# A change to a kernel

A Trainium2 kernel in raw Bass. Each change is traced through the code before it is run; then its result is given, and at the end why.

## The inputs

From the reference program:

~~~python
kernel_name = 'mk_gps_d1_gnn_r8_370fe0'
~~~

The reference program's inputs, by name, type and shape:

~~~text
x: float32 [6250, 256]
src: int32 [106250]
dst: int32 [106250]
L0_gnn_W1: float32 [256, 512]
L0_gnn_attn_l1: float32 [8, 64]
L0_gnn_attn_r1: float32 [8, 64]
L0_gnn_W2: float32 [512, 256]
L0_gnn_attn_l2: float32 [1, 256]
L0_gnn_attn_r2: float32 [1, 256]
L0_mix_Wq: float32 [256, 256]
L0_mix_Wkv: float32 [512, 256]
L0_mix_Wproj: float32 [256, 256]
L0_mix_bproj: float32 [256]
L0_ffn_Wr: float32 [256, 8]
L0_ffn_br: float32 [8]
L0_ffn_W1: float32 [8, 256, 256]
L0_ffn_b1: float32 [8, 256]
L0_ffn_g1: float32 [8, 256]
L0_ffn_be1: float32 [8, 256]
L0_ffn_m1: float32 [8, 256]
L0_ffn_v1: float32 [8, 256]
L0_ffn_W2: float32 [8, 256, 256]
L0_ffn_b2: float32 [8, 256]
L0_ffn_g2: float32 [8, 256]
L0_ffn_be2: float32 [8, 256]
L0_ffn_m2: float32 [8, 256]
L0_ffn_v2: float32 [8, 256]
L0_ffn_Wo: float32 [8, 256, 256]
L0_ffn_bo: float32 [8, 256]
~~~

## The kernel

This version passes the check below. Parts that the changes do not touch are left out, as marked.

~~~python
import concourse.bass as bass
from concourse import mybir
from contextlib import ExitStack
F32 = mybir.dt.float32
BF16 = mybir.dt.bfloat16
F32R = mybir.dt.float32r
I32 = mybir.dt.int32
ALU = mybir.AluOpType
ACT = mybir.ActivationFunctionType
AX = mybir.AxisListType
P = 128
NODES = 6250
D = 256
BK = 112
NB = 56
NP = NB * BK
EDGES = 106250
G = 15
T = NB * G
Q = 14
PB = NB // Q
J = T // Q
CAP = P * J
KB = NB // Q
GN = KB * BK
TR = P + 1
NROW = 1 + Q * TR
E = 8
HEADS = 8
MH = D // HEADS
BIG = 1.0e30
ROUND = 12582912.0
NONE = 4.0e6
CW = 2 * (P + 1)
HALVES = [(0, 8), (8, 15)]
# ... lines 36 to 42 stand in the diff
        self.buffers, self.ahead = buffers, ahead
        self.dim = width // heads
        self.table = width + 8
        self.row = width + 2 * heads
        self.den = width
        self.max = width + heads
        self.act_heads = act_heads
L1 = Layer("l1", 8, 512, 4, 2, 12)
L2 = Layer("l2", 1, 256, 1, 3, 6)
# ... lines 52 to 72 stand in the diff
        return ins
    def done(self):
        self.eng.wait_ge(self.sem, self.base + self.n)
    def block(self, n, per):
        self.base, self.n, self.per = n * per, 0, per
    def end(self):
        assert self.n == self.per, (self.n, self.per)
def broad(ap, n):
    return ap.unsqueeze(len(ap.shape)).to_broadcast([*ap.shape, n])
class Scope:
    def __init__(self, nc, tag):
        self.nc, self.tag, self.stack, self.held = nc, tag, ExitStack(), []
    def __enter__(self):
        self.stack.__enter__()
        return self
    def __exit__(self, *a):
        out = self.stack.__exit__(*a)
        if self.held and a[0] is None:
            self.nc.clear_and_free_semaphores(self.held)
            self.nc.all_engine_barrier()
        return out
    def sb(self, name, shape, dt=F32):
        return self.stack.enter_context(self.nc.sbuf_tensor(f"{self.tag}_{name}", shape, dt))
    def ps(self, name, shape, dt=F32):
        return self.stack.enter_context(self.nc.psum_tensor(f"{self.tag}_{name}", shape, dt))
    def sem(self, name):
        self.held.append(self.nc.alloc_semaphore(f"{self.tag}_{name}"))
        return self.held[-1]
    def sems(self, name, n=2):
        return [self.sem(f"{name}{i}") for i in range(n)]
    def block(self):
# ... lines 104 to 124 stand in the diff
        mv = s.sb("mv", [BK, NB, 2])
        sd = s.sb("sd", [BK, NB])
        rstd = s.sb("rstd", [BK, NB])
        xn = s.sb("xn", [BK, 2, D])
# ... lines 129 to 162 stand in the diff
            sp.wait_ge(blanked, 1)
            starts = a["starts"].rearrange("(p c t) h -> p c (t h)", p=P, c=GB)
# ... lines 165 to 175 stand in the diff
            sp.wait_ge(xt_out[1], 16 * (NB // 2))
        @block.gpsimd
        def _(pool):
# ... lines 179 to 312 stand in the diff
        nc.gpsimd.indirect_dma_start(
            out=starts, out_offset=bass.IndirectOffsetOnAxis(ap=k.index[:, 0, n:n + 1], axis=0),
            in_=k.er[:, n, 0:width], in_offset=None, bounds_check=P * T - 1, oob_is_err=False).then_inc(done, 16)
def index_pass(nc, a, k):
    with Scope(nc, "at") as s:
        ones = s.sb("ones", [P, P])
        below = s.sb("below", [NB, NB])
        four = s.sb("four", [NB, 3, Q])
        cum = s.sb("cum", [NB, BK])
        rsb = s.sb("rsb", [NB, P])
        lead = s.sb("lead", [NB, 1])
        seg = s.sb("seg", [P, 6, Q])
        v = s.sb("v", [P, 6, Q])
        inc = s.sb("inc", [P, 6, Q])
        exc = s.sb("exc", [P, 6, Q])
        c1 = s.sb("c1", [P, Q])
        mk = s.sb("mk", [P, 2, Q, Q])
        red = s.sb("red", [P, 4, Q])
        pos = s.sb("pos", [P, Q])
        tmp = s.sb("tmp", [P, 4, Q])
        over = s.sb("over", [P, Q])
        own_len = s.sb("own_len", [P, Q])
        own_at = s.sb("own_at", [P, Q])
        ali_at = s.sb("ali_at", [P, Q])
# ... lines 337 to 344 left out
        par = s.sb("par", [P, 3, Q], I32)
        piece = s.sb("piece", [Q, 3, Q])
        lone = s.sb("lone", [Q, 2])
        ali_i = s.sb("ali_i", [Q, 1], I32)
        piece_ready, piece_in = s.sem("piece_ready"), s.sem("piece_in")
# ... lines 350 to 361 left out
        took = s.sb("took", [P, 4, Q, J], I32)
        at_i = s.sb("at_i", [P, J], I32)
        at = s.sb("at", [P, J])
# ... lines 365 to 367 left out
        dst = s.sb("dst", [P, Q, J])
        own = s.sb("own", [P, Q])
        open_ = s.sb("open", [P, Q])
        inner = s.sb("inner", [P, 1])
        shift = s.sb("shift", [P, P])
# ... lines 373 to 375 left out
        p_s = s.ps("p_s", [P, 512])
        p_r = s.ps("p_r", [P, 512])
        p_n = s.ps("p_n", [P, 512])
        p_o = [s.ps(f"p_o{i}", [P, 512]) for i in range(4)]
        step, sum_asked, summed = s.sem("step"), s.sem("sum_asked"), s.sem("summed")
        turn_asked, turned, index_ready, scattered = s.sem("turn_asked"), s.sem("turned"), s.sem("index_ready"), s.sem("scattered")
# ... lines 382 to 385 left out
        def take(eng, i, pad, done):
            for q in range(Q):
                first = eng.value_load(par[0:1, i, q:q + 1], min_val=0, max_val=(Q + 1) * CAP)
                for j, edges in enumerate(pad):
                    eng.dma_start(took[:, 2 * j + i, q, :],
                                  edges[bass.ds(first, CAP)].rearrange("(p j) -> p j", p=P)).then_inc(done, 16)
        @block.sync
        def _(sp):
            sp.wait_ge(par_ready, 1)
            take(sp, 0, (k.dst_pad, k.src_pad), taken)
            sp.wait_ge(taken, 16 * 2 * Q)
        @block.gpsimd
        def _(pool):
            nc.gpsimd.iota(at_i[:, :], [[1, J]], base=0, channel_multiplier=J).then_inc(iota_made, 1)
            pool.wait_ge(index_ready, 1)
            scatter_starts(nc, k, pool, a["starts"], 8, None, scattered)
            pool.wait_ge(piece_ready, 1)
            nc.gpsimd.indirect_dma_start(out=k.ali_dst[:, :], out_offset=None, in_=k.dst_pad.unsqueeze(1),
                                         in_offset=bass.IndirectOffsetOnAxis(ap=ali_i[:, 0:1], axis=0)).then_inc(piece_in, 16)
# ... lines 405 to 407 left out
        def _(act):
            act.wait_ge(par_ready, 1)
            take(act, 1, (k.dst_pad, k.src_pad), taken2)
            act.wait_ge(taken2, 16 * 2 * Q)
        @block.vector
        def _(dve):
            c = Steps(dve, step)
# ... lines 415 to 417 left out
            def across(x):
                return x.unsqueeze(1).to_broadcast([P, Q, Q])
            c(V.memset(ones[:, :], 1.0))
            c(V.tensor_scalar(below[:, :], k.iota[0:NB, 0:NB], k.iop[0:NB, 0:1], None, ALU.is_gt))
            c(V.tensor_scalar(four[:, 0, :], k.iota[0:NB, 0:Q], -float(KB), k.iop[0:NB, 0:1], ALU.mult, ALU.add))
            c(V.memset(seg[:, :, :], 1.0))
            c(V.tensor_scalar(iopm[:, :], k.iop[:, :], -1.0, None, ALU.add))
            c.done()
            c(V.memset(seg[:, :, 0:1], 0.0))
            c(V.tensor_scalar(four[:, 1, :], four[:, 0, :], 0.0, None, ALU.is_ge))
            c(V.tensor_scalar(four[:, 2, :], four[:, 0, :], float(KB - 1), None, ALU.is_le))
            c(V.tensor_scalar(shift[:, :], k.iota[:, :], iopm[:, 0:1], None, ALU.is_equal))
            c(V.tensor_scalar(inner[:, :], k.iop[:, :], float(P - 1), None, ALU.is_lt))
            c.done()
            c(V.tensor_tensor(four[:, 1, :], four[:, 1, :], four[:, 2, :], ALU.mult))
            c(V.tensor_tensor_scan(cum[:, :], ones[0:NB, 0:BK], k.hist[:, :], 0.0, ALU.mult, ALU.add))
            c.done()
            V.tensor_copy(rsb[:, :], cum[:, BK - 1:BK].to_broadcast([NB, P])).then_inc(sum_asked, 1)
# ... lines 436 to 438 left out
            c(V.tensor_scalar(c1[:, :], p_s[:, 16:16 + Q], -float(CAP), None, ALU.add))
            c.done()
            c(V.tensor_scalar(cum[:, :], cum[:, :], lead[:, 0:1], None, ALU.add))
            c(V.tensor_scalar(v[:, 2, :], c1[:, :], 0.0, None, ALU.max))
            c(V.tensor_scalar(v[:, 3, :], c1[:, :], 0.0, None, ALU.is_equal))
# ... lines 444 to 447 left out
            c(V.tensor_tensor(edge[:, 0, :], cum[:, :], k.hist[:, :], ALU.subtract))
            c(V.tensor_scalar(edge[:, 1, :], cum[:, :], -1.0, None, ALU.add))
            c.done()
            flat = "p a q -> p (a q)"
            c(V.tensor_tensor_scan(inc[:, :, :].rearrange(flat), seg[:, :, :].rearrange(flat), v[:, :, :].rearrange(flat),
                                   0.0, ALU.mult, ALU.add))
            c.done()
            c(V.tensor_tensor(exc[:, :, :], inc[:, :, :], v[:, :, :], ALU.subtract))
            c.done()
            dn, up, small, big = v[:, 1, :], v[:, 2, :], v[:, 4, :], v[:, 5, :]
            c(V.tensor_tensor(mk[:, 0, :, :], broad(exc[:, 1, :], Q), across(inc[:, 2, :]), ALU.is_lt))
# ... lines 459 to 461 left out
            c(V.tensor_tensor(mk[:, 0, :, :], mk[:, 0, :, :], broad(small, Q), ALU.mult))
# ... lines 463 to 466 left out
            c(V.tensor_reduce(red[:, 0, :], over_last(mk[:, 0, :, :]), AX.X, ALU.add))
            c(V.tensor_reduce(red[:, 1, :], mk[:, 0, :, :], AX.X, ALU.add))
            c(V.tensor_tensor(mk[:, 1, :, :], mk[:, 0, :, :], broad(dn, Q), ALU.mult))
            c.done()
            c(V.tensor_reduce(red[:, 2, :], over_last(mk[:, 1, :, :]), AX.X, ALU.add))
            c(V.tensor_tensor(tmp[:, 0, :], exc[:, 4, :], red[:, 1, :], ALU.subtract))
# ... lines 473 to 479 left out
            c(V.tensor_tensor(over[:, :], red[:, 2, :], inc[:, 2, :], ALU.subtract))
            c(V.tensor_tensor(own_at[:, :], red[:, 2, :], exc[:, 2, :], ALU.subtract))
# ... lines 482 to 520 left out
            V.memset(ones[:, 0:1], 1.0).then_inc(par_ready, 1)
# ... lines 522 to 587 left out
            dve.wait_ge(turned, 1)
# ... lines 589 to 591 left out
            V.memset(ones[:, 0:1], 1.0).then_inc(index_ready, 1)
# ... lines 593 to 605 left out
            V.memset(ones[:, 0:1], 1.0).then_inc(piece_ready, 1)
            dve.wait_ge(piece_ready, 1)
# ... lines 608 to 655 left out
        def _(pe):
# ... lines 657 to 662 left out
            last.then_inc(turned, 1)
            pe.wait_ge(own_ready, 1)
            nc.tensor.matmul(p_n[:, 0:Q], shift[:, :], dst[:, :, 0], start=True, stop=True).then_inc(shifted, 1)
# ... lines 666 to 669 left out
class Mixing:
    HALF = NB // 2
    def __init__(self, nc, a, k, s, tails, stored):
        self.nc, self.a, self.k, self.tails = nc, a, k, tails
        self.wkv = s.sb("wkv", [P, 2, 512])
        self.wq = s.sb("wq", [P, 2, D])
        self.wproj = s.sb("wproj", [P, 2, D])
        self.bproj = s.sb("bproj", [1, D])
        self.one = s.sb("one", [1, BK])
        self.zero = s.sb("zero", [P, CW])
        self.xt = s.sb("xt", [P, 2, 2, BK])
        self.low = s.sb("low", [P, 512])
        self.exps = s.sb("exps", [P, 512])
        self.kphi = s.sb("kphi", [BK, D])
        self.vext = s.sb("vext", [BK, 2, P + 1])
        self.qt = s.sb("qt", [P, 2 * BK])
        self.cbd = s.sb("cbd", [P, 2, P])
        self.ksum = s.sb("ksum", [P, 2, 4])
        self.q = s.sb("q", [P, 2, 2 * BK])
        self.x = s.sb("x", [BK, 2, D])
        self.den = s.sb("den", [BK, 8])
        self.att = s.sb("att", [BK, D])
        self.att_t = s.sb("att_t", [P, 2 * BK])
        self.res = s.sb("res", [BK, 2, D])
        self.p_kv, self.p_q, self.p_c = s.ps("p_kv", [P, 512]), s.ps("p_q", [P, 512]), s.ps("p_c", [P, 512])
        self.loaded, self.zeroed, self.step = s.sem("qkv_loaded"), s.sem("zeroed"), s.sem("ctx_step")
        self.xt_in, self.projected = s.sems("xt_in"), s.sem("projected")
        self.low_ready, self.exp_ready = s.sem("low_ready"), s.sem("exp_ready")
        self.phi_ready, self.q_kept, self.q_out = s.sem("phi_ready"), s.sem("q_kept"), s.sem("q_out")
        self.ctx_added, self.ctx_ready, self.ctx_spread = s.sem("ctx_added"), s.sem("ctx_ready"), s.sem("ctx_spread")
        self.q_in, self.x_in, self.den_step = s.sems("q_in"), s.sems("x_in"), s.sem("den_step")
        self.ad_ready, self.att_ready, self.turned = s.sem("ad_ready"), s.sem("att_ready"), s.sem("att_turned")
        self.att_kept, self.o_ready, self.res_ready = s.sem("att_kept"), s.sem("o_ready"), s.sem("res_ready")
        self.res_out = s.sems("res_out")
# ... lines 704 to 706 left out
    def sync_first(self, sp):
        a = self.a
        sp.dma_start(self.wkv[:, :, :], a["wkv"].rearrange("(k p) n -> p k n", p=P)).then_inc(self.loaded, 16)
        sp.dma_start(self.wq[:, :, :], a["wq"].rearrange("(k p) n -> p k n", p=P)).then_inc(self.loaded, 16)
        sp.dma_start(self.wproj[:, :, :], a["wproj"].rearrange("(k p) n -> p k n", p=P)).then_inc(self.loaded, 16)
        sp.dma_start(self.bproj[:, :], a["bproj"]).then_inc(self.loaded, 16)
        for t in (0, 1):
            self.load_turned(sp, t)
    def load_turned(self, sp, t):
        wait(sp, self.projected, t - 1)
        sp.dma_start(self.xt[:, t % 2, :, :].rearrange("p m v -> p (m v)"),
                     self.k.turned[:, t * 2 * BK:(t + 1) * 2 * BK]).then_inc(self.xt_in[t % 2], 16)
    def load_query(self, sp, t):
# ... lines 720 to 722 left out
        sp.dma_start(self.x[:, t % 2, :], self.a["x"][t * BK:(t + 1) * BK, :]).then_inc(self.x_in[t % 2], 16)
# ... lines 724 to 743 left out
    def vector_first(self, dve):
# ... lines 745 to 747 left out
        nc.vector.memset(self.zero[:, :], 0.0).then_inc(self.zeroed, 1)
# ... lines 749 to 762 left out
    def spread(self, dve):
# ... lines 764 to 768 left out
        for m in range(2):
            at = m * (P + 1)
# ... lines 771 to 775 left out
        nc.vector.memset(self.zero[:, 0:1], 0.0).then_inc(self.ctx_spread, 1)
    def quotient(self, dve, t):
# ... lines 778 to 784 left out
        nc.vector.tensor_tensor(self.att[:, :].rearrange("p (h e) -> p h e", h=HEADS),
                                self.p_kv[0:BK, 0:D].rearrange("p (h e) -> p h e", h=HEADS),
                                broad(self.den[:, :], MH), ALU.mult).then_inc(self.att_ready, 1)
    def residual(self, dve, t):
        nc = self.nc
        dve.wait_ge(self.o_ready, t + 1)
        dve.wait_ge(self.x_in[t % 2], t // 2 * 16 + 16)
# ... lines 792 to 822 left out
    def turn(self, act, t):
        act.wait_ge(self.turned, t + 1)
        wait(act, self.o_ready, t)
        self.nc.scalar.copy(self.att_t[:, :], self.p_q[:, 0:2 * BK]).then_inc(self.att_kept, 1)
# ... lines 827 to 838 left out
    def project(self, pe, t):
        nc = self.nc
        if t == 0:
            pe.wait_ge(self.loaded, 16 * 4)
            pe.wait_ge(self.zeroed, 1)
            nc.tensor.matmul(self.p_c[:, 0:CW], self.zero[:, 0:P], self.zero[:, :], start=True, stop=False,
                             skip_group_check=True)
        pe.wait_ge(self.xt_in[t % 2], t // 2 * 16 + 16)
        wait(pe, self.q_kept, t)
        for kt in range(2):
# ... lines 849 to 854 left out
    def context(self, pe, t):
# ... lines 856 to 861 left out
        if t == NB - 1:
            nc.tensor.matmul(self.p_c[:, 0:CW], self.zero[:, 0:P], self.zero[:, :], start=False, stop=True,
                             skip_group_check=True).then_inc(self.ctx_ready, 1)
# ... lines 865 to 875 left out
    def turn_back(self, pe, t):
# ... lines 877 to 880 left out
        last.then_inc(self.turned, 1)
    def output(self, pe, t):
# ... lines 883 to 888 left out
        nc.tensor.matmul(self.p_c[0:BK, 0:D], self.one[:, :], self.bproj[:, :], start=False, stop=True).then_inc(self.o_ready, 1)
# ... lines 890 to 940 left out
class Tails:
    def __init__(self, nc, a, k, L, s, sums):
        self.nc, self.k, self.L, self.tails = nc, k, L, sums
        H, R, W = L.heads, L.row, L.width
        self.fin = s.sb("fin", [P, R])
        self.chain = s.sb("chain", [H, 2, P])
        self.gm = s.sb("gm", [P, H])
        self.dd = s.sb("dd", [P, 2, H])
        self.ss = s.sb("ss", [P, 2, H])
        self.ts = s.sb("ts", [P, W + H])
        self.tl = s.sb("tl", [P, R])
        self.cr = s.sb("cr", [P, R])
        self.cb = s.sb("cb", [P, R])
        self.sel = s.sb("sel", [P, P])
        self.none = s.sb("none", [1, R])
        self.p_w = s.ps("p_w", [P, 512])
        self.p_x = s.ps("p_x", [P, 512])
        self.step, self.scan_step = s.sem("tail_step"), s.sem("scan_step")
        self.kept, self.turned, self.scanned, self.back = s.sem("fin_kept"), s.sem("max_turned"), s.sem("max_scanned"), s.sem("max_back")
        self.exp_asked, self.exp_done = s.sem("exp_asked"), s.sem("exp_done")
        self.asked, self.summed, self.ready = s.sem("tail_asked"), s.sem("tail_summed"), s.sem("tail_ready")
        self.spread, self.cb_ready = s.sem("carry_spread"), s.sem("cb_ready")
        self.out, self.none_set = s.sem("tail_out"), s.sem("none_set")
        self.at_s, self.at_g, self.at_d, self.at_c = 0, P, P + 8, P + 16
# ... lines 965 to 971 left out
    def scalar_keep(self, act, q, final):
        wait(act, self.ready, q)
        self.nc.scalar.copy(self.fin[:, :], final).then_inc(self.kept, 1)
    def tensor_turn(self, pe, q):
        L = self.L
        pe.wait_ge(self.kept, q + 1)
        self.nc.tensor.transpose(self.p_x[0:L.heads, self.at_s:self.at_s + P], self.fin[:, L.max:L.row], self.k.ident[:, :]
                                 ).then_inc(self.turned, 1)
    def vector_scan(self, dve, q):
        nc, k, H = self.nc, self.k, self.L.heads
        dve.wait_ge(self.turned, q + 1)
# ... lines 983 to 1061 left out
    def vector(self, dve, n, j):
# ... lines 1063 to 1065 left out
        at = n % PB * G + j
# ... lines 1067 to 1074 left out
    def scalar(self, act, n, j):
# ... lines 1076 to 1078 left out
        at = n % PB * G + j
# ... lines 1080 to 1095 left out
def edge_pass(nc, a, k, L, work_of):
# ... lines 1097 to 1100 left out
    with Scope(nc, "e" + L.name[1]) as s:
        er = s.sb("er", [P, T, EW])
# ... lines 1103 to 1118 left out
        er_in, er0_in, step, er_ready = s.sem("er_in"), s.sem("er0_in"), s.sem("step"), s.sem("er_ready")
        head_step = s.sem("head_step")
        rows_in = s.sems("rows_in", B)
        d_ready, wr_ready = s.sem("d_ready"), s.sem("wr_ready")
        scaled, summed = s.sem("scaled"), s.sem("summed")
        dm_ready, den_ready = s.sems("dm_ready"), s.sem("den_ready")
        stored = s.sems("stored")
# ... lines 1126 to 1130 left out
        def _(sp):
            sp.wait_ge(ali_out, 16)
            sp.dma_start(er[:, :, :].rearrange("p (q j) h -> p q (j h)", q=Q), starts.rearrange("(q p j) h -> p q (j h)", p=P, q=Q)).then_inc(er_in, 16)
# ... lines 1134 to 1136 left out
            for n in range(NB):
                work.sync_start(sp, n)
                for i, (c0, c1) in enumerate(HALVES):
# ... lines 1140 to 1142 left out
                    sp.wait_ge(summed, n * G + c1)
                    sp.wait_ge(dm_ready[i], n + 1)
                    sp.dma_start(out[n // PB, :, n % PB * G + c0:n % PB * G + c1, :], ring[:, i, 0:c1 - c0, :]).then_inc(stored[i], 16)
# ... lines 1146 to 1150 left out
        def _(pool):
            nc.gpsimd.indirect_dma_start(out=er_ali[:, :], out_offset=None, in_=er_table,
                                         in_offset=bass.IndirectOffsetOnAxis(ap=k.ali_dst[:, 0:1], axis=0)).then_inc(ali_in, 16)
            pool.wait_ge(ali_in, 16)
            nc.gpsimd.indirect_dma_start(
                out=starts, out_offset=bass.IndirectOffsetOnAxis(ap=k.ali_row[:, 0:1], axis=0),
                in_=er_ali[:, 0:EW], in_offset=None, bounds_check=P * T - 1, oob_is_err=False).then_inc(ali_out, 16)
            for q in range(Q):
                nc.gpsimd.indirect_dma_start(out=er0[:, q, :], out_offset=None, in_=er_table,
                                             in_offset=bass.IndirectOffsetOnAxis(ap=k.dst0[:, q:q + 1], axis=0)
                                             ).then_inc(er0_in, 16)
            for n in range(NB):
                for g in range(G):
                    wait(pool, summed, (n - B) * G + g + 1)
                    nc.gpsimd.indirect_dma_start(out=rows[:, n % B, g, :], out_offset=None, in_=table,
                                                 in_offset=bass.IndirectOffsetOnAxis(ap=k.src[:, n * G + g:n * G + g + 1], axis=0)
# ... lines 1167 to 1170 left out
        def _(dve):
# ... lines 1172 to 1190 left out
            flat = "p h j -> p (h j)"
            by_head = "p (h e) -> p h e"
            ch = Steps(dve, head_step)
            def head(n):
                b = n % 2
                dve.wait_ge(rows_in[n % B], (n // B + 1) * 16 * G)
# ... lines 1197 to 1214 left out
                nc.vector.tensor_tensor(d[:, :, 1:G1], eext[:, :, 1:G1], mext[:, b, :, 1:G1], ALU.subtract).then_inc(d_ready, 1)
            head(0)
            for n in range(NB):
# ... lines 1218 to 1223 left out
                wait(dve, summed, n * G)
# ... lines 1225 to 1232 left out
                dve.wait_ge(scaled, n * G + 1)
                nc.vector.tensor_tensor(ring[:, 0, 0, 0:W], ring[:, 0, 0, 0:W], rows[:, rb, 0, 0:W], ALU.add).then_inc(summed, 1)
                c.done()
                nc.vector.tensor_tensor_scan(dext[:, b, :, :].rearrange(flat), kext[:, :, :].rearrange(flat),
                                             wr[:, b, :, :].rearrange(flat), 0.0, ALU.mult, ALU.add).then_inc(den_ready, 1)
                for i, (c0, c1) in enumerate(HALVES):
                    if i == 1:
                        wait(dve, stored[1], n * 16)
                    for j in range(max(c0, 1), c1):
# ... lines 1242 to 1248 left out
                        dve.wait_ge(scaled, n * G + (j + 1))
                        dve.wait_ge(summed, n * G + j)
# ... lines 1251 to 1254 left out
        def _(act):
            work.scalar_first(act)
            act.wait_ge(er_ready, 1)
            for n in range(NB):
                b, rb = n % 2, n % B
                act.wait_ge(d_ready, n + 1)
                wait(act, summed, (n - 1) * G)
# ... lines 1262 to 1265 left out
                for i, (c0, c1) in enumerate(HALVES):
                    for j in range(c0, c1):
                        for h in range(AH):
                            at = slice(h * dim, (h + 1) * dim)
# ... lines 1270 to 1279 left out
                if n % PB == PB - 1:
                    act.wait_ge(summed, (n + 1) * G)
# ... lines 1282 to 1287 left out
def hidden_pass(nc, a, k):
    L = L1
    with Scope(nc, "hi") as s:
        w2 = s.sb("w2", [P, 4, D + 16])
        alr = s.sb("alr", [P, 2, D])
        prod = s.sb("prod", [P, 4, D])
# ... lines 1294 to 1305 left out
        frow = s.sb("frow", [BK, 2, L2.table])
        p_t = [s.ps(f"p_t{i}", [P, 512]) for i in range(2)]
        p_f = [s.ps(f"p_f{i}", [P, 512]) for i in range(2)]
        loaded, step, wlr_ready = s.sem("loaded"), s.sem("step"), s.sem("wlr_ready")
        rows_in, d_ready, sc_ready = s.sems("rows_in", 2 * KB), s.sem("d_ready"), s.sem("sc_ready")
        agg_ready, neg_ready, ex_ready = s.sem("agg_ready"), s.sem("neg_ready"), s.sem("ex_ready")
        hid_ready, t_ready, ht_ready, f_ready = s.sem("hid_ready"), s.sem("t_ready"), s.sem("ht_ready"), s.sem("f_ready")
        er_kept, row_copied, row_out, er_out = s.sem("er_kept"), s.sem("row_copied"), s.sems("row_out"), s.sem("er_out")
# ... lines 1314 to 1316 left out
        def _(sp):
            sp.dma_start(w2[:, :, 0:D], a["w2"].rearrange("(k p) n -> p k n", p=P)).then_inc(loaded, 16)
            sp.dma_start(alr[:, 0, :], a["al2"].to_broadcast([P, D])).then_inc(loaded, 16)
            sp.dma_start(alr[:, 1, :], a["ar2"].to_broadcast([P, D])).then_inc(loaded, 16)
        @block.gpsimd
        def _(pool):
            def scatter(n):
                pool.wait_ge(er_kept, n + 1)
                nc.gpsimd.indirect_dma_start(
                    out=k.starts2, out_offset=bass.IndirectOffsetOnAxis(ap=k.index[:, 0, n:n + 1], axis=0),
                    in_=k.er[:, n, 0:1], in_offset=None, bounds_check=P * T - 1, oob_is_err=False).then_inc(scattered, 16)
            for n in range(NB):
                b = n % (2 * KB)
                wait(pool, agg_ready, n - 2 * KB + 1)
                for i, (at, src) in enumerate([(1, a["sums1"]), (2, k.tails1)]):
                    nc.gpsimd.indirect_dma_start(out=rows[:, b, i, :], out_offset=None, in_=src,
                                                 in_offset=bass.IndirectOffsetOnAxis(ap=k.index[:, at, n:n + 1], axis=0)
# ... lines 1334 to 1340 left out
        def _(dve):
# ... lines 1342 to 1344 left out
            dve.wait_ge(loaded, 48)
# ... lines 1346 to 1350 left out
            nc.vector.memset(prod[:, 0, 0:1], 0.0).then_inc(wlr_ready, 1)
            def shares(g):
                gb = g % 2
                c1.block(g, 6)
                at = rows[:, gb * KB:(gb + 1) * KB, :, :]
# ... lines 1356 to 1381 left out
            for n in range(NB):
                g, i, b = n // KB, n % KB, n % 2
                at = rows[:, n % (2 * KB), :, :]
# ... lines 1385 to 1399 left out
        def _(act):
# ... lines 1401 to 1404 left out
            def turned(n, b):
                act.wait_ge(t_ready, n + 1)
                wait(act, f_ready, n - 1)
                nc.scalar.copy(ht[:, b, :, :].rearrange("p k v -> p (k v)"), p_t[b][:, 0:4 * BK]).then_inc(ht_ready, 1)
# ... lines 1409 to 1458 left out
class Experts:
    LAST = (Q + 2) * PB
    def __init__(self, nc, a, k, s, tails, stored):
# ... lines 1462 to 1473 left out
        self.shift = s.sb("shift", [P, 2, E * 2])
# ... lines 1475 to 1481 left out
        self.stats = s.sb("stats", [BK, KB, 6])
        self.mv = s.sb("mv", [BK, KB, 2])
        self.var = s.sb("var", [BK, KB])
        self.sd = s.sb("sd", [BK, KB])
        self.rstd = s.sb("rstd", [BK, KB])
        self.xt = s.sb("xt", [P, 2, GN])
# ... lines 1488 to 1501 left out
        self.step, self.gate_step, self.first_step = s.sem("join_step"), s.sem("gate_step"), s.sem("first_step")
# ... lines 1503 to 1507 left out
        self.xn_ready, self.t_ready, self.xt_ready = s.sem("xn_ready"), s.sem("t_ready"), s.sem("xt_ready")
# ... lines 1509 to 1515 left out
    def at(self, f, e, mt):
# ... lines 1517 to 1562 left out
    def gather(self, pool, g, i, j):
# ... lines 1564 to 1571 left out
        src = self.k.tails2[0:1 + (g + 1) * TR, :] if j else self.a["sums2"][0:(g + 1) * CAP, :]
        nc.gpsimd.indirect_dma_start(out=self.rows[:, i, j, :], out_offset=None, in_=src,
                                     in_offset=bass.IndirectOffsetOnAxis(
# ... lines 1575 to 1584 left out
    def vector_first(self, dve):
        nc, k, bn, scale, shift = self.nc, self.k, self.bn, self.scale, self.shift
        c = Steps(dve, self.first_step)
        nc.vector.memset(self.bo[:, :, :], 0.0).then_inc(self.bo_set, 1)
        for q in range(Q):
            first = dve.value_load(k.block[0:1, 0, q:q + 1], min_val=0, max_val=NB - KB)
# ... lines 1591 to 1679 left out
    def norm(self, dve, g):
        nc = self.nc
        c = self.join_steps(dve, g, 22)
        dve.wait_ge(self.sd_done, g + 1)
        c(nc.vector.reciprocal(self.rstd[:, :], self.sd[:, :]))
        c.done()
        for i in range(KB):
            nc.vector.tensor_scalar(self.rows[:, i, 0, 0:D], self.y[:, g % 3, i, :], self.mv[:, i, 0:1], self.rstd[:, i:i + 1],
                                    ALU.subtract, ALU.mult).then_inc(self.xn_ready, 1)
# ... lines 1689 to 1763 left out
    def turned(self, act, g, bank):
        act.wait_ge(self.t_ready, 2 * g + bank + 1)
        wait(act, self.gate_ready, g)
        wait(act, self.a_filled, self.at(g, 0, 0))
        for i in range(2):
            at = (2 * bank + i) * BK
            last = self.nc.scalar.copy(self.xt[:, :, at:at + BK],
                                       self.p_u[bank][:, i * 2 * BK:(i + 1) * 2 * BK].rearrange("p (m v) -> p m v", m=2))
        last.then_inc(self.xt_ready, 1)
# ... lines 1773 to 1834 left out
        for bank in range(2):
# ... lines 1836 to 1842 left out
    def turn(self, pe, g):
# ... lines 1844 to 1846 left out
        for i in range(KB):
# ... lines 1848 to 1850 left out
            for mt in range(2):
                at = (i % 2 * 2 + mt) * BK
# ... lines 1853 to 1868 left out
        for bank in range(2):
# ... lines 1870 to 1921 left out
        k.turned = scratch("turned", (P, NB * 2 * BK))
        k.queries = scratch("queries", (P, NB * 2 * BK))
        k.dst_pad = scratch("dst_pad", ((Q + 2) * CAP,), I32)
        k.src_pad = scratch("src_pad", ((Q + 2) * CAP,), I32)
# ... lines 1926 to 1928 left out
        k.iota = k.sb("iota", [P, P])
        k.iop = k.sb("iop", [P, 1])
        k.ident = k.sb("ident", [P, P])
# ... lines 1932 to 1934 left out
        k.src = k.sb("src", [P, T], I32)
# ... lines 1936 to 1943 left out
            k.er = nodes.sb("er", [BK, NB, 8])
            k.hist = nodes.sb("hist", [NB, BK])
# ... lines 1946 to 1990 left out
~~~

## The check

Each version is built for the chip and then run in the instruction-level simulator with its race detector on. The run must end, and the outputs must be finite and agree with the reference within bounds. A version can fail by a data race, a semaphore race, a deadlock, NaN or inf, wrong values, a read of memory that it has not written, or a refusal by the build. The simulator fills memory that was never written with NaN and refuses most reads of bytes that still belong to an earlier tile.

## Change 1, to the kernel above

~~~diff
--- before.py
+++ after.py
@@ -36,7 +36,9 @@
 LENGTH = [c1 - c0 for c0, c1 in HALVES]
 GB = 7
 XB = NB // GB
-assert P * T == Q * CAP >= EDGES and NP >= NODES and NB % GB == 0 and NB % 2 == 0
+SW = 320
+SL = P * T // SW // BK
+assert P * T == Q * CAP >= EDGES and NP >= NODES and NB % GB == 0 and NB % 2 == 0 and SL * SW * BK == P * T
 class Layer:
     def __init__(self, name, heads, width, act_heads, buffers, ahead):
         self.name, self.heads, self.width = name, heads, width
@@ -52,21 +54,9 @@
 def wait(eng, sem, value):
     if not isinstance(value, int) or value > 0:
         eng.wait_ge(sem, value)
-def sweep(eng, body):
-    body(0, 0, 0)
-    body(1, 1, 0)
-    with eng.Fori(1, NB // 2 - 1, 1) as t:
-        body(t * 2, 0, t)
-        body(t * 2 + 1, 1, t)
-    body(NB - 2, 0, NB // 2 - 1)
-    body(NB - 1, 1, NB // 2 - 1)
-def wait_apart(eng, own, sem, value, passed):
-    eng.wait_ge(sem, value)
-    own.sem_inc(passed)
 class Steps:
-    def __init__(self, eng, sem, passed=None):
+    def __init__(self, eng, sem):
         self.eng, self.sem, self.base, self.n = eng, sem, 0, 0
-        self.passed = passed
     def __call__(self, ins):
         ins.then_inc(self.sem, 1)
         self.n += 1
@@ -104,21 +94,26 @@
         return self.stack.enter_context(self.nc.Block())
 def node_pass(nc, a, k):
     with Scope(nc, "na") as s:
-        w1 = s.sb("w1", [P, 2, 512])
+        w1 = s.sb("w1", [P, 2, 2, D + 8])
         alr = s.sb("alr", [P, 2, 512])
-        prod = s.sb("prod", [P, 512])
-        wlr = s.sb("wlr", [P, 2, 16])
+        prod = s.sb("prod", [P, 2, D])
         io_i = s.sb("io_i", [P, P], I32)
         iop_i = s.sb("iop_i", [P, 1], I32)
-        io_b = s.sb("io_b", [P, P], BF16)
-        zero = s.sb("zero", [P, P])
-        dst = s.sb("dst", [P, T], I32)
-        dstf = s.sb("dstf", [P, T])
-        hif = s.sb("hif", [P, T])
-        hi = s.sb("hi", [P, T], BF16)
-        lo = s.sb("lo", [P, T], BF16)
-        oneh = s.sb("oneh", [P, 2, G, NB], BF16)
-        onel = s.sb("onel", [P, 2, G, BK], BF16)
+        first_i = s.sb("first_i", [BK, SL, 2], I32)
+        first = s.sb("first", [BK, SL])
+        thr = s.sb("thr", [BK, SL, NB])
+        own = s.sb("own", [BK, NB])
+        ones = s.sb("ones", [BK, 1], BF16)
+        mask = s.sb("mask", [BK, 2, SL, BK], BF16)
+        piece = s.sb("piece", [BK, NB], I32)
+        found = s.sb("found", [BK, 4, SW], I32)
+        under = s.sb("under", [BK, SW], BF16)
+        within = s.sb("within", [BK, NB])
+        cum = s.sb("cum", [BK, NB])
+        cum1 = s.sb("cum1", [BK, NB])
+        iop1 = s.sb("iop1", [BK, 1])
+        shift = s.sb("shift", [BK, BK])
+        corner = s.sb("corner", [BK, BK])
         x = s.sb("x", [BK, NB, D])
         blank = s.sb("blank", [P, T // GB * 8])
         stats = s.sb("stats", [BK, NB, 6])
@@ -129,34 +124,37 @@
         xt = s.sb("xt", [P, 2, 2, BK])
         frow = s.sb("frow", [BK, 2, L1.table])
         p_t = [s.ps(f"p_t{i}", [P, 512]) for i in range(2)]
-        p_f = [s.ps(f"p_f{i}", [P, 512]) for i in range(2)]
-        p_lr = [s.ps(f"p_lr{i}", [P, 512]) for i in range(2)]
-        p_acc = s.ps("p_acc", [P, 512])
-        p_h = p_acc[0:NB, 0:BK]
-        loaded, dst_in, pad_out = s.sem("loaded"), s.sem("dst_in"), s.sem("pad_out")
+        p_f = [[s.ps(f"p_f{i}{h}", [P, 512]) for h in range(2)] for i in range(2)]
+        p_c = [s.ps(f"p_c{i}", [P, 512]) for i in range(2)]
+        p_h = p_c[0]
+        loaded, first_in, pad_out = s.sem("loaded"), s.sem("first_in"), s.sem("pad_out")
         iota_made, step = s.sem("iota_made"), s.sem("step")
         const_ready, wlr_ready = s.sem("const_ready"), s.sem("wlr_ready")
         x_in = s.sems("x_in", GB)
-        passed, mv_ready, rstd_ready = s.sem("passed"), s.sem("mv_ready"), s.sem("rstd_ready")
+        mv_ready, rstd_ready = s.sem("mv_ready"), s.sem("rstd_ready")
         xn_ready, t_ready, xt_ready = s.sem("xn_ready"), s.sem("t_ready"), s.sem("xt_ready")
         f_ready = s.sem("f_ready")
         row_copied, row_out, xt_out = s.sem("row_copied"), s.sems("row_out"), s.sems("xt_out")
-        onehot_ready, counted = s.sem("onehot_ready"), s.sem("counted")
-        lr_copied, acc_ready, er_out = s.sem("lr_copied"), s.sem("acc_ready"), s.sem("er_out")
-        blanked, blank_out, passed_sp = s.sem("blanked"), s.sem("blank_out"), s.sem("passed_sp")
+        mask_ready, counted, piece_ready = s.sem("mask_ready"), s.sem("counted"), s.sem("piece_ready")
+        found_in, within_ready = s.sems("found_in", 4), s.sem("within_ready")
+        cum_ready, hist_ready, er_out = s.sem("cum_ready"), s.sem("hist_ready"), s.sem("er_out")
+        blanked, blank_out = s.sem("blanked"), s.sem("blank_out")
         block = s.block()
+        flat_dst = a["dst"].rearrange("p t -> (p t)")
         @block.sync
         def _(sp):
-            sp.dma_start(dst[:, :], a["dst"]).then_inc(dst_in, 16)
+            sp.dma_start(first_i[:, :, :], flat_dst.rearrange("(i p w) -> p i w", i=SL, p=BK)[:, :, 0:2]).then_inc(first_in, 16)
             for i in range(GB):
                 n = i * XB
                 sp.dma_start(x[:, n:n + XB, :], a["x"][n * BK:(n + XB) * BK, :].rearrange("(n p) d -> p n d", p=BK)
                              ).then_inc(x_in[i], 16)
                 if i == 0:
-                    sp.dma_start(w1[:, :, :], a["w1"].rearrange("(k p) n -> p k n", p=P)).then_inc(loaded, 16)
+                    w1_in = a["w1"].rearrange("(k p) (h n) -> p k h n", p=P, h=2)
+                    for kt in range(2):
+                        sp.dma_start(w1[:, kt, :, 0:D], w1_in[:, kt, :, :]).then_inc(loaded, 16)
                     sp.dma_start(alr[:, 0, :], a["al1"].to_broadcast([P, 512])).then_inc(loaded, 16)
                     sp.dma_start(alr[:, 1, :], a["ar1"].to_broadcast([P, 512])).then_inc(loaded, 16)
-            for pad, flat in ((k.dst_pad, a["dst"].rearrange("p t -> (p t)")), (k.src_pad, a["src"].rearrange("p t -> (p t)"))):
+            for pad, flat in ((k.dst_pad, flat_dst), (k.src_pad, a["src"].rearrange("p t -> (p t)"))):
                 sp.dma_start(pad[CAP:CAP + Q * CAP], flat).then_inc(pad_out, 16)
                 sp.dma_start(pad[0:CAP], flat[0:CAP]).then_inc(pad_out, 16)
                 sp.dma_start(pad[CAP + Q * CAP:2 * CAP + Q * CAP], flat[0:CAP]).then_inc(pad_out, 16)
@@ -165,11 +163,10 @@
             for i in range(GB):
                 sp.dma_start(starts[:, i, :], blank[:, :]).then_inc(blank_out, 16)
             sp.dma_start(k.starts2.rearrange("(p t) h -> p (t h)", p=P), blank[:, 0:T]).then_inc(blank_out, 16)
-            def keep_turned(n, b, use):
-                wait_apart(sp, nc.sync, xt_ready, n + 1, passed_sp)
-                sp.dma_start(k.turned[:, bass.ds(n * 2 * BK, 2 * BK)], xt[:, b, :, :].rearrange("p m v -> p (m v)")
-                             ).then_inc(xt_out[b], 16)
-            sweep(sp, keep_turned)
+            for n in range(NB):
+                sp.wait_ge(xt_ready, n + 1)
+                sp.dma_start(k.turned[:, n * 2 * BK:(n + 1) * 2 * BK], xt[:, n % 2, :, :].rearrange("p m v -> p (m v)")
+                             ).then_inc(xt_out[n % 2], 16)
             sp.wait_ge(pad_out, 16 * 6)
             sp.wait_ge(blank_out, 16 * (GB + 1))
             sp.wait_ge(xt_out[0], 16 * (NB // 2))
@@ -179,134 +176,184 @@
             nc.gpsimd.iota(io_i[:, :], [[1, P]], base=0, channel_multiplier=0).then_inc(iota_made, 1)
             nc.gpsimd.iota(iop_i[:, :], [[0, 1]], base=0, channel_multiplier=1).then_inc(iota_made, 1)
             nc.gpsimd.memset(blank[:, :], 0.0).then_inc(blanked, 1)
+            pieces = flat_dst.rearrange("(c w) -> c w", w=SW)
+            for n in range(NB):
+                pool.wait_ge(piece_ready, n + 1)
+                wait(pool, within_ready, n - 3)
+                nc.gpsimd.indirect_dma_start(out=found[:, n % 4, :], out_offset=None, in_=pieces,
+                                             in_offset=bass.IndirectOffsetOnAxis(ap=piece[:, n:n + 1], axis=0)
+                                             ).then_inc(found_in[n % 4], 16)
         @block.vector
         def _(dve):
-            c = Steps(dve, step, passed)
+            V = nc.vector
+            c = Steps(dve, step)
             dve.wait_ge(iota_made, 2)
-            c(nc.vector.tensor_copy(k.iota[:, :], io_i[:, :]))
-            c(nc.vector.tensor_copy(io_b[:, :], io_i[:, :]))
-            c(nc.vector.tensor_copy(k.iop[:, :], iop_i[:, :]))
-            c(nc.vector.memset(zero[:, :], 0.0))
-            c.done()
-            nc.vector.tensor_scalar(k.ident[:, :], k.iota[:, :], k.iop[:, 0:1], None, ALU.is_equal).then_inc(const_ready, 1)
-            dve.wait_ge(dst_in, 16)
-            c(nc.vector.tensor_copy(dstf[:, :], dst[:, :]))
-            c.done()
-            c(nc.vector.tensor_scalar(hif[:, :], dstf[:, :], 0.5, 1.0 / BK, ALU.add, ALU.mult))
-            c.done()
-            c(nc.vector.tensor_scalar(hif[:, :], hif[:, :], -0.5, ROUND, ALU.add, ALU.add))
-            c.done()
-            c(nc.vector.tensor_scalar(hif[:, :], hif[:, :], -ROUND, None, ALU.add))
-            c.done()
-            c(nc.vector.tensor_copy(hi[:, :], hif[:, :]))
-            c(nc.vector.scalar_tensor_tensor(lo[:, :], hif[:, :], -float(BK), dstf[:, :], ALU.mult, ALU.add))
-            c.done()
+            c(V.tensor_copy(k.iota[:, :], io_i[:, :]))
+            c(V.tensor_copy(k.iop[:, :], iop_i[:, :]))
+            c(V.memset(ones[:, :], 1.0))
+            c(V.memset(corner[:, :], 0.0))
+            c.done()
+            V.tensor_scalar(k.ident[:, :], k.iota[:, :], k.iop[:, 0:1], None, ALU.is_equal).then_inc(const_ready, 1)
+            c(V.tensor_scalar(own[:, :], k.iota[0:BK, 0:NB], float(BK), k.iop[0:BK, 0:1], ALU.mult, ALU.add))
+            c(V.tensor_scalar(iop1[:, :], k.iop[0:BK, :], 1.0, None, ALU.add))
+            c(V.tensor_scalar(corner[:, 0:1], k.iop[0:BK, :], float(BK - 1), None, ALU.is_equal))
+            dve.wait_ge(first_in, 16)
+            c(V.tensor_copy(first[:, :], first_i[:, :, 0]))
+            c.done()
+            c(V.tensor_scalar(shift[:, :], k.iota[0:BK, 0:BK], iop1[:, 0:1], None, ALU.is_equal))
+            for i in range(SL):
+                c(V.tensor_scalar(thr[:, i, :], k.iota[0:BK, 0:NB], -float(BK), first[:, i:i + 1], ALU.mult, ALU.add))
+            c.done()
+            def deviations(i):
+                c.done()
+                for n in range(i * XB, (i + 1) * XB):
+                    c(V.bn_aggr(mv[:, n, :], stats[:, n, :]))
+                c.done()
+                at = slice(i * XB, (i + 1) * XB)
+                V.tensor_scalar(rstd[:, at], mv[:, at, 1], 1e-5, None, ALU.add).then_inc(mv_ready, 1)
+            def inverses(i):
+                at = slice(i * XB, (i + 1) * XB)
+                dve.wait_ge(rstd_ready, i + 1)
+                c(V.reciprocal(rstd[:, at], sd[:, at]))
+                c.done()
+            def norm(n):
+                wait(dve, t_ready, n - 1)
+                V.tensor_scalar(xn[:, n % 2, :], x[:, n, :], mv[:, n, 0:1], rstd[:, n:n + 1], ALU.subtract, ALU.mult
+                                ).then_inc(xn_ready, 1)
+            def reached(n):
+                wait(dve, counted, n - 1)
+                V.tensor_tensor(mask[:, n % 2, :, :], k.iota[0:BK, 0:BK].unsqueeze(1).to_broadcast([BK, SL, BK]),
+                                broad(thr[:, :, n], BK), ALU.is_ge).then_inc(mask_ready, 1)
+            def chosen(n):
+                dve.wait_ge(counted, n + 1)
+                V.tensor_scalar(piece[:, n:n + 1], p_c[n % 2][0:BK, 0:1], -1.0, 0.0, ALU.add, ALU.max).then_inc(piece_ready, 1)
+            def inside(n):
+                dve.wait_ge(found_in[n % 4], n // 4 * 16 + 16)
+                wait(dve, within_ready, n)
+                c(V.tensor_tensor(under[:, :], found[:, n % 4, :], own[:, n:n + 1].to_broadcast([BK, SW]), ALU.is_le))
+                c.done()
+                V.tensor_reduce(within[:, n:n + 1], under[:, :], AX.X, ALU.add).then_inc(within_ready, 1)
+            dve.wait_ge(x_in[0], 16)
+            for n in range(XB):
+                c(V.bn_stats(stats[:, n, :], x[:, n, :]))
+            deviations(0)
+            dve.wait_ge(loaded, 4 * 16)
+            for kt in range(2):
+                for lr in range(2):
+                    c(V.tensor_tensor(prod[:, :, :], w1[:, kt, :, 0:D],
+                                      alr[:, lr, :].rearrange("p (h n) -> p h n", h=2), ALU.mult))
+                    c.done()
+                    c(V.tensor_reduce(w1[:, kt, lr, D:D + 8], prod[:, :, :].rearrange("p g (h d) -> p (g h) d", h=4),
+                                      AX.X, ALU.add))
+                    c.done()
+            V.memset(prod[:, 0, 0:1], 0.0).then_inc(wlr_ready, 1)
+            inverses(0)
+            norm(0)
             for n in range(NB):
-                if n % XB == 0:
-                    dve.wait_ge(x_in[n // XB], 16)
-                c(nc.vector.bn_stats(stats[:, n, :], x[:, n, :]))
-                if n == XB - 1:
-                    dve.wait_ge(loaded, 3 * 16)
-                    for kt in range(2):
-                        for lr in range(2):
-                            c(nc.vector.tensor_tensor(prod[:, :], w1[:, kt, :], alr[:, lr, :], ALU.mult))
-                            c.done()
-                            c(nc.vector.tensor_reduce(wlr[:, kt, 8 * lr:8 * lr + 8],
-                                                      prod[:, :].rearrange("p (h d) -> p h d", h=8), AX.X, ALU.add))
-                            c.done()
-                    nc.vector.memset(prod[:, 0:1], 0.0).then_inc(wlr_ready, 1)
-            c.done()
-            nc.vector.sem_inc(passed)
-            for n in range(NB):
-                c(nc.vector.bn_aggr(mv[:, n, :], stats[:, n, :]))
-            c.done()
-            nc.vector.tensor_scalar(rstd[:, :], mv[:, :, 1], 1e-5, None, ALU.add).then_inc(mv_ready, 1)
-            dve.wait_ge(rstd_ready, 1)
-            c(nc.vector.reciprocal(rstd[:, :], sd[:, :]))
-            c.done()
-            def norm(n, b):
-                wait(dve, t_ready, n - 1)
-                nc.vector.tensor_scalar(xn[:, b, :], x[:, bass.ds(n, 1), :].rearrange("p a d -> p (a d)"),
-                                        mv[:, bass.ds(n, 1), 0:1].rearrange("p a d -> p (a d)"),
-                                        rstd[:, bass.ds(n, 1)], ALU.subtract, ALU.mult).then_inc(xn_ready, 1)
-            norm(0, 0)
-            def vec(n, b, use):
-                if not (isinstance(n, int) and n == NB - 1):
-                    norm(n + 1, 1 - b)
-                wait(dve, counted, n - 1)
-                nc.vector.tensor_tensor(oneh[:, b, :, :], broad(hi[:, bass.ds(n * G, G)], NB),
-                                        io_b[:, 0:NB].unsqueeze(1).to_broadcast([P, G, NB]), ALU.is_equal)
-                nc.vector.tensor_tensor(onel[:, b, :, :], broad(lo[:, bass.ds(n * G, G)], BK),
-                                        io_b[:, 0:BK].unsqueeze(1).to_broadcast([P, G, BK]),
-                                        ALU.is_equal).then_inc(onehot_ready, 1)
-                dve.wait_ge(f_ready, n + 1)
-                wait(dve, row_out[b], use * 16)
-                nc.vector.tensor_copy(frow[:, b, 512:520], p_lr[b][0:BK, 0:8])
-                nc.vector.tensor_copy(k.er[:, bass.ds(n, 1), :].rearrange("p a h -> p (a h)"),
-                                      p_lr[b][0:BK, 8:16]).then_inc(lr_copied, 1)
-            sweep(dve, vec)
-            dve.wait_ge(acc_ready, 1)
-            nc.vector.tensor_copy(k.hist[:, :], p_h)
+                i, m = n // XB, n % XB
+                if n < NB - 1:
+                    norm(n + 1)
+                reached(n)
+                if i < GB - 1:
+                    if m == 0:
+                        dve.wait_ge(x_in[i + 1], 16)
+                    if m < XB // 2:
+                        for v in (n + XB + m, n + XB + m + 1):
+                            c(V.bn_stats(stats[:, v, :], x[:, v, :]))
+                    if m == XB // 2:
+                        deviations(i + 1)
+                    if m == XB - 2:
+                        inverses(i + 1)
+                if n >= 1:
+                    chosen(n - 1)
+                if n >= 4:
+                    inside(n - 4)
+            chosen(NB - 1)
+            for n in range(NB - 4, NB):
+                inside(n)
+            dve.wait_ge(within_ready, NB)
+            dve.wait_ge(piece_ready, NB)
+            c(V.tensor_copy(cum[:, :], piece[:, :]))
+            c(V.memset(cum1[:, 0:1], 0.0))
+            c.done()
+            c(V.scalar_tensor_tensor(cum[:, :], cum[:, :], float(SW), within[:, :], ALU.mult, ALU.add))
+            c.done()
+            V.tensor_copy(cum1[:, 1:NB], cum[:, 0:NB - 1]).then_inc(cum_ready, 1)
+            dve.wait_ge(hist_ready, 1)
+            c(V.tensor_copy(k.hist[:, :], p_h[0:NB, 0:BK]))
+            c.done()
+            c(V.tensor_tensor(k.hist[:, :], k.hist[:, :], p_h[0:NB, P:P + BK], ALU.subtract))
+            c.done()
         @block.scalar
         def _(act):
-            act.wait_ge(mv_ready, 1)
-            nc.scalar.activation(sd[:, :], rstd[:, :], ACT.Sqrt).then_inc(rstd_ready, 1)
-            def turned(n, b, use):
+            def deviation(i):
+                at = slice(i * XB, (i + 1) * XB)
+                act.wait_ge(mv_ready, i + 1)
+                nc.scalar.activation(sd[:, at], rstd[:, at], ACT.Sqrt).then_inc(rstd_ready, 1)
+            def turned(n):
+                b = n % 2
                 act.wait_ge(t_ready, n + 1)
                 wait(act, f_ready, n - 1)
-                wait(act, xt_out[b], use * 16)
+                wait(act, xt_out[b], n // 2 * 16)
                 nc.scalar.copy(xt[:, b, :, :], p_t[b][:, 0:2 * BK].rearrange("p (m v) -> p m v", m=2)).then_inc(xt_ready, 1)
-            turned(0, 0, 0)
-            def sca(n, b, use):
-                if not (isinstance(n, int) and n == NB - 1):
-                    turned(n + 1, 1 - b, use + b)
+            deviation(0)
+            turned(0)
+            for n in range(NB):
+                b = n % 2
+                if n < NB - 1:
+                    turned(n + 1)
                 act.wait_ge(f_ready, n + 1)
-                wait(act, row_out[b], use * 16)
-                nc.scalar.copy(frow[:, b, 0:512], p_f[b][0:BK, :]).then_inc(row_copied, 1)
+                wait(act, row_out[b], n // 2 * 16)
+                nc.scalar.copy(frow[:, b, 0:D], p_f[b][0][0:BK, 0:D])
+                nc.scalar.copy(frow[:, b, D:2 * D], p_f[b][1][0:BK, 0:D])
+                nc.scalar.copy(frow[:, b, 512:520], p_f[b][0][0:BK, D:D + 8])
+                nc.scalar.copy(k.er[:, n, :], p_f[b][1][0:BK, D:D + 8]).then_inc(row_copied, 1)
                 act.wait_ge(row_copied, n + 1)
-                act.wait_ge(lr_copied, n + 1)
-                act.dma_start(a["table1"][bass.ds(n * BK, BK), :], frow[:, b, :]).then_inc(row_out[b], 16)
-            sweep(act, sca)
+                act.dma_start(a["table1"][n * BK:(n + 1) * BK, :], frow[:, b, :]).then_inc(row_out[b], 16)
+                if n % XB == XB // 2 and n // XB < GB - 1:
+                    deviation(n // XB + 1)
             act.dma_start(a["er1"].rearrange("(n p) h -> p n h", p=BK), k.er[:, :, :]).then_inc(er_out, 16)
             act.wait_ge(er_out, 16)
             act.wait_ge(row_out[0], 16 * (NB // 2))
             act.wait_ge(row_out[1], 16 * (NB // 2))
         @block.tensor
         def _(pe):
-            def transposes(n, b):
+            def transposes(n):
+                b = n % 2
                 pe.wait_ge(xn_ready, n + 1)
                 wait(pe, xt_ready, n - 1)
                 for m in range(2):
                     last = nc.tensor.transpose(p_t[b][:, m * BK:(m + 1) * BK], xn[:, b, m * P:(m + 1) * P], k.ident[0:BK, 0:BK])
                 last.then_inc(t_ready, 1)
-            def products(n, b):
+            def products(n):
+                b = n % 2
                 pe.wait_ge(xt_ready, n + 1)
                 wait(pe, row_copied, n - 1)
-                wait(pe, lr_copied, n - 1)
                 for kt in range(2):
-                    nc.tensor.matmul(p_f[b][0:BK, :], xt[:, b, kt, :], w1[:, kt, :], start=kt == 0, stop=kt == 1)
-                for kt in range(2):
-                    last = nc.tensor.matmul(p_lr[b][0:BK, 0:16], xt[:, b, kt, :], wlr[:, kt, :], start=kt == 0, stop=kt == 1)
+                    for h in range(2):
+                        last = nc.tensor.matmul(p_f[b][h][0:BK, 0:D + 8], xt[:, b, kt, :], w1[:, kt, h, :],
+                                                start=kt == 0, stop=kt == 1)
                 last.then_inc(f_ready, 1)
-            def count(n, b):
-                pe.wait_ge(onehot_ready, n + 1)
-                for g in range(G):
-                    last = nc.tensor.matmul(p_h, oneh[:, b, g, :], onel[:, b, g, :],
-                                            start=False, stop=False, skip_group_check=True)
+            def count(n):
+                pe.wait_ge(mask_ready, n + 1)
+                wait(pe, piece_ready, n - 1)
+                for i in range(SL):
+                    last = nc.tensor.matmul(p_c[n % 2][0:BK, 0:1], mask[:, n % 2, i, :], ones[:, :],
+                                            start=i == 0, stop=i == SL - 1)
                 last.then_inc(counted, 1)
             pe.wait_ge(const_ready, 1)
             pe.wait_ge(wlr_ready, 1)
-            pe.wait_ge(loaded, 3 * 16)
-            nc.tensor.matmul(p_h, zero[:, 0:NB], zero[:, 0:BK], start=True, stop=False, skip_group_check=True)
-            transposes(0, 0)
-            def mat(n, b, use):
-                if not (isinstance(n, int) and n == NB - 1):
-                    transposes(n + 1, 1 - b)
-                products(n, b)
-                count(n, b)
-            sweep(pe, mat)
-            nc.tensor.matmul(p_h, zero[:, 0:NB], zero[:, 0:BK], start=False, stop=True,
-                             skip_group_check=True).then_inc(acc_ready, 1)
+            pe.wait_ge(loaded, 4 * 16)
+            transposes(0)
+            for n in range(NB):
+                if n < NB - 1:
+                    transposes(n + 1)
+                products(n)
+                count(n)
+            pe.wait_ge(cum_ready, 1)
+            nc.tensor.matmul(p_h[0:NB, 0:BK], cum[:, :], k.ident[0:BK, 0:BK], start=True, stop=True)
+            nc.tensor.matmul(p_h[0:NB, P:P + BK], cum[:, :], shift[:, :], start=True, stop=False)
+            nc.tensor.matmul(p_h[0:NB, P:P + BK], cum1[:, :], corner[:, :], start=False, stop=True).then_inc(hist_ready, 1)
 def scatter_starts(nc, k, pool, starts, width, ready, done):
     for n in range(NB):
         wait(pool, ready, n + 1 if ready else 0)
~~~

### Trace

1. Hunks in order.
 - Constants: SW=320, SL=107520/320/112=3, new assert.
 - Helpers: `sweep`, `wait_apart` and the `passed` argument go.
 - Tensors: `w1` becomes [P,2,2,264]; the one-hot buffers go; `first`, `thr`, `own`, `mask`, `piece`, `found`, `under`, `within`, `cum`, `cum1`, `shift`, `corner` come.
 - PSUM: p_t 2, p_f 4, p_c 2; `p_h` is `p_c[0]`.
 - Semaphores: `found_in` (4), `mask_ready`, `piece_ready`, `within_ready`, `cum_ready`, `hist_ready` come; `lr_copied`, `acc_ready`, `passed` go.
 - SP: strided load of `first_i`, split load of `w1`, unrolled `keep_turned`.
 - Pool: 56 gathers.
 - DVE, ACT, PE: bodies rewritten and unrolled.

2. Space. PSUM is 8 banks of 8, and each new tile is one bank; the printed lines show no PSUM held outside scopes. In SBUF the removed dst, dstf, hif, hi, lo, oneh and onel take about 23 KB per partition; `found` (5120 B), `mask` (1344 B), `thr` (672 B) and the small ones are less. Growth is negative.

3. Is the piece layout right? 3·112·320=107520, so the assert holds. `first_i` takes chunk i·112+p at [p,i]; `pieces` has row c = elements 320c onward. The two agree.

4. The arithmetic. `thr[p,i,n]` = first − 112n, and `mask` = (j ≥ thr), so the sum over p and i is the number of chunks whose first dst ≤ 112n+j. `piece` = max(count−1, 0). `under` compares the 320 gathered values with `own`=112n+p, so 320·piece+within is the number of edges with dst ≤ node. For count 0, piece 0 is gathered and within is 0: correct. This needs flat dst ascending; the setup is not printed, but `take` cuts contiguous CAP ranges of `dst_pad` at starts built from running sums of the histogram, which presumes that order. Padding values are also unseen.

5. The difference. `cum.T @ ident` gives [56,112]; `shift[p,j]` is j==p+1, giving cum of node j−1; `corner[111,0]`=1 with `cum1[:,n]`=cum[:,n−1] fills j=0, and `cum1[:,0:1]` is memset. All of `corner` is memset, with `c.done()` before column 0 is rewritten. Counts below 2^24 are exact in fp32. `within` sums 0/1 bf16 into an fp32 output, at most 320.

6. Does the second `start=True` in `p_h` spoil the first group? The Trainium skill's PSUM page says first_mm clears bits, not data, over the bank. The first group (cols 0:112) is already stopped; the second (cols 128:240) opens, and its second matmul with start=False finds its own bits set and adds. Cols 0:112 are only read afterwards. The data survives.

7. DVE setup. `own`, `iop1`, `corner`, `first` all precede a `c.done()`; `shift` and `thr` follow it and are closed by the next. `ones` and `k.iota` were done before. PE reads `ones` after `mask_ready`, whose producer was issued after those waits; `shift` and `corner` likewise through `cum_ready`.

8. Weights. `loaded` receives 2+2=4 increments of 16, and both DVE and PE wait for 64. `prod` viewed as (g h) d with h=4 gives 8 heads of 64, matching the 512 columns. DVE writes `w1[:, kt, lr, D:D+8]`, disjoint from the DMA columns, and `wlr_ready` follows `c.done()`. Half 0 carries the lr=0 columns into frow 512:520, half 1 lr=1 into `k.er`, as the old p_lr columns did.

9. Group pipeline, XB=8. At n=8i+m, m=0..3, v=8(i+1)+2m and +1: all eight stats. m=4 runs `deviations(i+1)`, m=6 `inverses(i+1)`, m=7 `norm(8(i+1))`. `x_in[i+1]` is awaited at m=0. The last group is excluded by i < GB−1.

10. Deadlock at m=6? Take n=6: DVE awaits rstd_ready 2, which ACT gives at the end of its trip 4. That trip needs t_ready 6 (`norm(5)`, DVE trip 4) and f_ready 5. PE trip 4 needs mask_ready up to 4 for the earlier counts, and `count(3)` needs piece_ready 2, from `chosen(1)` at DVE trip 2. DVE trip 6 earlier awaits counted 5 in `reached(6)`: `count(4)`, needing mask_ready 5 and piece_ready 3, from `chosen(2)` in trip 3. Every term is earlier, so there is no cycle. Trips 14 to 46 repeat it shifted.

11. p_c banks. `count(n)` awaits piece_ready ≥ n−1, so `chosen(n−2)` has read the same bank. `chosen(n−1)` reads the other bank. `reached(n)` awaits counted n−1, so `count(n−2)` is finished with that mask half. The final matmuls follow `cum_ready`, after piece_ready 56.

12. Gathers. Gather n awaits piece_ready n+1 and within_ready n−3, so `inside(n−4)` is finished with slot n%4. n=4: within_ready 1, which DVE trip 4 gives. `inside(n)` awaits found_in[n%4] at 16(n//4)+16: n=0 at 16, n=4 at 32, n=55 at 224 (14 gathers per slot). One DMA per semaphore is in flight, so no other increment can meet the wait. `under` reuse is guarded by `wait(dve, within_ready, n)`. Piece columns are disjoint. Pieces run 0..335, in bounds.

13. ACT. Four copies, with the increment on the last; the DMA follows `act.wait_ge(row_copied, n + 1)`. The ScalarE queue is strict FIFO in the PSUM page, so the last completion covers the earlier copies; the untouched `last.then_inc(self.xt_ready, 1)` relies on this too. `products(n)` awaits row_copied n−1, freeing both p_f banks. `frow` awaits row_out[b] 16·(n//2); `xt` awaits f_ready n−1 and xt_out. The er1 store follows row_copied 56.

14. Operands. Each VectorE instruction has at most one PSUM input, and no write narrower than four bytes lands in PSUM. SBUF inputs all start at partition 0. The compare mixes int32 and fp32; streams are converted to fp32, exact here. N=264 fits a bank. `k.hist` subtract follows `c.done()`.

15. Removed names: `sweep`, `wait_apart` and `passed` have no printed caller left; hidden lines could, but nothing shows it. No wait remains on a removed semaphore.

16. Weighing. No fault was found. The riskiest new access is the reuse of the `found` ring, closed by `wait(pool, within_ready, n - 3)`; what remains open is the unseen order of padded dst. The forecast is a pass.

Verdict before the run: it passes the check (chance of passing: 85 in 100).

### Result

The version passed the check. It also gave the right result on a Trainium2 chip.

## Why change 1 passed

A near version failed with a data race:

~~~text
PsumBankConflict: PSUM bank conflict (core 0): DVE READ(na_p_c) and the earlier PE WRITE(na_p_c) both use PSUM bank 6, partitions 0-31, and nothing orders them: the earlier instruction is PE instruction #20 and engine DVE is only synchronized with PE instructions through #11.
Prior Instruction I-2016 :  PE Matmult out=[dt.float32@na_p_c_set+1:[[512, 112], [1, 1]]] in=[dt.bfloat16@na_ones_set:[[1, 112], [1, 1]], dt.bfloat16@na_mask_set+560:[[672, 112], [1, 112]]] start_tensor_calc=False stop_tensor_calc=True tile_size=(128, 128) tile_position=(0, 0)  update:S[na_counted]++1
[cut]
~~~

From that version to this one:

~~~diff
--- before.py
+++ after.py
@@ -126,6 +126,6 @@
         p_t = [s.ps(f"p_t{i}", [P, 512]) for i in range(2)]
         p_f = [[s.ps(f"p_f{i}{h}", [P, 512]) for h in range(2)] for i in range(2)]
-        p_c = s.ps("p_c", [P, 512])
-        p_h = s.ps("p_h", [P, 512])
+        p_c = [s.ps(f"p_c{i}", [P, 512]) for i in range(2)]
+        p_h = p_c[0]
         loaded, first_in, pad_out = s.sem("loaded"), s.sem("first_in"), s.sem("pad_out")
         iota_made, step = s.sem("iota_made"), s.sem("step")
@@ -227,5 +227,5 @@
             def chosen(n):
                 dve.wait_ge(counted, n + 1)
-                V.tensor_scalar(piece[:, n:n + 1], p_c[0:BK, n:n + 1], -1.0, 0.0, ALU.add, ALU.max).then_inc(piece_ready, 1)
+                V.tensor_scalar(piece[:, n:n + 1], p_c[n % 2][0:BK, 0:1], -1.0, 0.0, ALU.add, ALU.max).then_inc(piece_ready, 1)
             def inside(n):
                 dve.wait_ge(found_in[n % 4], n // 4 * 16 + 16)
@@ -273,5 +273,6 @@
                 inside(n)
             dve.wait_ge(within_ready, NB)
-            c(V.tensor_scalar(cum[:, :], p_c[0:BK, 0:NB], -1.0, 0.0, ALU.add, ALU.max))
+            dve.wait_ge(piece_ready, NB)
+            c(V.tensor_copy(cum[:, :], piece[:, :]))
             c(V.memset(cum1[:, 0:1], 0.0))
             c.done()
@@ -336,6 +337,7 @@
             def count(n):
                 pe.wait_ge(mask_ready, n + 1)
+                wait(pe, piece_ready, n - 1)
                 for i in range(SL):
-                    last = nc.tensor.matmul(p_c[0:BK, n:n + 1], mask[:, n % 2, i, :], ones[:, :],
+                    last = nc.tensor.matmul(p_c[n % 2][0:BK, 0:1], mask[:, n % 2, i, :], ones[:, :],
                                             start=i == 0, stop=i == SL - 1)
                 last.then_inc(counted, 1)
~~~

The place most likely to break is the chunk count, where PE writes small sums in PSUM while DVE reads earlier ones. The deciding rule is in the skill's PSUM page and in the message: two engines must be ordered per bank and 32-partition quadrant, even at different columns.

In the near version all 56 counts lay in one bank, as columns of `p_c`. The prior instruction writes `na_p_c_set+1` from `na_mask_set+560`, which is column 1, mask half 1, i=2: the last matmul of `count(1)`. Counting PE instructions agrees: 2 transposes, then 2+4+3 in trip 0 make 11, and trip 1 makes 20. DVE, synchronized through #11, had met only `counted` 1, so the reader is `chosen(0)` on column 0: `chosen(1)` would first have waited for `counted` 2. Nothing held `count(1)` back.

Here `p_c[n % 2]` puts adjacent counts in different banks, and `wait(pe, piece_ready, n - 1)` holds `count(n)` until `chosen(n-2)` has read the same bank. `chosen(n-1)`, which may still run, reads the other bank. The alternation is what removes the reported fault. The wait spells out an order that `mask_ready` already implies, since `count(n)` awaits `reached(n)`, which DVE issues after `chosen(n-2)` in its FIFO queue. The reuse of `p_c[0]` as `p_h` comes after `cum_ready`, which follows `dve.wait_ge(piece_ready, NB)`.

The trace in hindsight. Step 11 decided it: "`chosen(n−1)` reads the other bank", with the `piece_ready` wait covering `chosen(n−2)`. The near version fell into the first of these: `count(n)` beside `chosen(n−1)` in one bank. Recounted: 336 chunks, so pieces 0..335; last `found_in` wait 224; `inverses` at trips 6 to 46; `loaded` at 64. Step 16 put the `found` ring first as the riskiest access, although the near run broke at the count bank. Step 4 rested on an unprinted ordering of dst, and step 15 on hidden callers; the pass settles both for this input and build.

To carry over. When PE fills one column per trip while DVE reads an earlier column, check the bank rather than the column: alternate banks, and make PE wait for the read of the bank it is about to reuse.
